# A change to a kernel

A Trainium2 kernel in raw Bass. Each change is traced through the code before it is run; then its result is given, and at the end why.

## The inputs

From the reference program:

~~~python
kernel_name = 'mk_recurrent_d1_jaxref_r4_6749d9'
~~~

The reference program's inputs, by name, type and shape:

~~~text
L0_attn_x: float32 [8, 512, 512]
L0_attn_Wq: float32 [512, 512]
L0_attn_bq: float32 [512]
L0_attn_Wk: float32 [512, 512]
L0_attn_bk: float32 [512]
L0_attn_Wv: float32 [512, 512]
L0_attn_bv: float32 [512]
L0_attn_Wo: float32 [512, 512]
L0_attn_bo: float32 [512]
L0_ffn_SU_ug: float32 [512]
L0_ffn_SU_dp: float32 [2048]
L0_ffn_Wscale_ug: float32 [4096]
L0_ffn_Wscale_dp: float32 [512]
L0_ffn_W_up: float32 [2048, 512]
L0_ffn_W_gate: float32 [2048, 512]
L0_ffn_W_down: float32 [512, 2048]
~~~

## The kernel

This version passes the check below. Parts that the changes do not touch are left out, as marked.

~~~python
from contextlib import ExitStack
import concourse.bass as bass
from concourse import mybir
F32 = mybir.dt.float32
F16 = mybir.dt.float16
BF16 = mybir.dt.bfloat16
I32 = mybir.dt.int32
ALU = mybir.AluOpType
ACT = mybir.ActivationFunctionType
AX_X = mybir.AxisListType.X
REDUCE_MAX = bass.bass_isa.ReduceOp.max
P = 128
CHUNKS, T, D = 8, 512, 512
F = 2048
HEAD_DIM = D // 16
KB = D // P
TB = T // P
NI = F // P
EPS = 1e-5
PAIRS = CHUNKS // 2
FP = NI // 2
QKV_GROUPS = 6
GROUPS = QKV_GROUPS + 2 * FP
LOADS = GROUPS + 2 * (KB + 1)
RING = (1, 2, 3, 4, 0)
X_SCALE = 256.0
TOP, TOP_SUM = 14, 12
TINY, TINY_ROOT = 27, 77
# ... lines 29 to 34 stand in the diff
K, V, Q, O = range(4)
IS_GATE, IS_UP = 3, 4
GATE, UP = 0, 1
HI, LO = 0, 1
B11, B21, B22, T1, T2, T3, T4 = range(7)
B12 = T1
# ... lines 41 to 61 stand in the diff
def tiles_before(p, g):
    return 4 * (p * sum(kind_of(j) in ON_ACT for j in range(GROUPS)) + sum(kind_of(j) in ON_ACT for j in range(g)))
def nth(p, g):
    return GROUPS * (p - 1) + g
def down_of(n):
    e, at = divmod(n - DOWN_FROM, DOWN_EVERY)
# ... lines 68 to 72 left out
def build(nc, x, wk_t, wv_t, wq_t, wo_t, ug_t, down_t, vecs, rows, ident_in, hada_in, out):
# ... lines 74 to 77 left out
    with ExitStack() as ctx_stack:
        def sb(name, shape, dt=F32):
            return ctx_stack.enter_context(nc.sbuf_tensor(name, shape, dt))
        def sem(name):
            return ctx_stack.enter_context(nc.semaphore(name))
# ... lines 83 to 88 left out
        x_ln, t_sums, b12 = work[:, 0:8, :], work[:, 8:12, :], work[:, 12, :]
        ctx = sb("ctx", [P, 9, 512])
        x_res = sb("x_res", [P, TB, 512])
        gate_g = sb("gate_g", [P, 2, 512])
        s_f = sb("s_f", [P, 2, 512])
        row = sb("row", [P, 2, D])
        bo_row, ws_row = row[:, 0, :], row[:, 1, :]
# ... lines 96 to 108 left out
        M_SU, M_GATE, M_UP, M_COEF, M_DOWN = 4, 5, 6, 7, 8
        norms = sb("norms", [P, 2 * NI])
        minus_half = sb("minus_half", [P, 2 * TB])
        ones = sb("ones", [P, 1], BF16)
        pw = sb("pw", [P, NI])
        s_attn, i_attn = sb("s_attn", [P, 4]), sb("i_attn", [P, 4])
        bv_in = sb("bv_in", [P, KB])
        s_ug, i_ug = sb("s_ug", [P, 2]), sb("i_ug", [P, 2])
        su_out = sb("su_out", [P, 2, KB])
        su2, bound = sb("su2", [P, 1]), sb("bound", [P, NI])
        s_h, i_h = sb("s_h", [P, NI]), sb("i_h", [P, NI])
        gate_out, up_out = sb("gate_out", [P, NI]), sb("up_out", [P, NI])
        coef_down = sb("coef_down", [P, NI])
        coef_e = sb("coef_e", [P, NI])
        s_d, i_d = sb("s_d", [P, KB]), sb("i_d", [P, KB])
# ... lines 124 to 129 stand in the diff
        bank = [ctx_stack.enter_context(nc.psum_tensor(f"bank{i}", [P, 512], F32)) for i in range(8)]
        ident_loaded, vec_loaded, hada_loaded = sem("ident_loaded"), sem("vec_loaded"), sem("hada_loaded")
        rows_loaded = sem("rows_loaded")
        x_first_loaded = [sem(f"x_first_loaded{t}") for t in range(2 * TB)]
        x_ln_loaded = [sem(f"x_ln_loaded{c}") for c in range(2)]
        attn_raw_loaded = [sem(f"attn_raw_loaded{m}") for m in range(4)]
        ug_loaded = [sem(f"ug_loaded{i}") for i in range(FP)]
# ... lines 137 to 143 left out
        x_res_loaded = [sem(f"x_res_loaded{t}") for t in range(TB)]
        out_stored = [sem(f"out_stored{t}") for t in range(TB)]
        prep_step = sem("prep_step")
        halves_set, ones_set = sem("halves_set"), sem("ones_set")
        attn_squared, attn_bounded, attn_scaled = sem("attn_squared"), sem("attn_bounded"), sem("attn_scaled")
        squared, normed = sem("squared"), sem("normed")
        norms_read = sem("norms_read")
        max_ready, max_all_ready = sem("max_ready"), sem("max_all_ready")
# ... lines 152 to 159 left out
        var_ready, rstd_ready, xn_ready, xp_done = sem("var_ready"), sem("rstd_ready"), sem("xn_ready"), sem("xp_done")
        b12_copied, x_hi, t_made = sem("b12_copied"), sem("x_hi"), sem("t_made")
        x_read, x_ready = sem("x_read"), sem("x_ready")
        plain_done, product_done = sem("plain_done"), sem("product_done")
# ... lines 164 to 167 left out
        h_made, h_hi, h_ready = sem("h_made"), sem("h_hi"), sem("h_ready")
        quad_done, o_done = sem("quad_done"), sem("o_done")
        z_ready, gate_ready, o_read, out_ready = sem("z_ready"), sem("gate_ready"), sem("o_read"), sem("out_ready")
# ... lines 171 to 183 left out
        def quad(slot):
            return ring[:, slot, :].rearrange("p (e k s n) -> p e k s n", e=KB, k=KB, s=2)
# ... lines 186 to 209 left out
        def wait_taken(eng, p, g, j):
            kind = kind_of(g)
            if kind in ON_ACT:
                eng.wait_ge(act_tiles, tiles_before(p, g) + j + 1)
            elif kind == V:
                eng.wait_ge(kv_made, 8 * p + 4 * (g // 3) + j + 1)
            else:
                eng.wait_ge(h_made, 32 * p + 4 * ((g - QKV_GROUPS) // 2) + j + 1)
        def wait_free(eng, p, g, j):
            if g < 3:
                eng.wait_ge(x_ready, 2 * p + 2)
# ... lines 221 to 229 left out
            else:
                eng.wait_ge(h_ready, 32 * p + 4 * i + j + 1)
        def tile_in(eng, p, g, j):
            if p == 0:
                eng.wait_ge(plain_done, 4 * g + j + 1)
# ... lines 235 to 238 left out
        def _(sp):
# ... lines 240 to 265 left out
            def wait_used(p, n):
                cc, q = divmod(n - GROUPS, KB + 1)
                if n < GROUPS:
                    sp.wait_ge(product_done, 7 * nth(p, n) + 7)
                elif q < KB:
                    sp.wait_ge(quad_done, KB * (2 * p + cc) + q + 1)
                else:
                    sp.wait_ge(o_done, TB * (2 * p + cc + 1))
            def load(p, n):
                slot, q = slot_of(p, n), (n - GROUPS) % (KB + 1)
# ... lines 276 to 278 left out
                elif slot in (3, 4):
                    sp.wait_ge(quad_done, 7 + slot - 3)
                elif slot == 0:
                    sp.wait_ge(o_done, 2 * TB)
# ... lines 283 to 293 left out
                sp.dma_start(ring[:, slot, :], src).then_inc(slot_loaded[slot], 16)
            def load_x(p):
                sp.wait_ge(h_ready, 32 * p)
                for c in range(2):
                    sp.dma_start(x_ln[:, TB * c:TB * c + TB, :], tokens(2 * p + c)).then_inc(x_ln_loaded[c], 16)
            def load_res(c):
                for t in range(TB):
# ... lines 301 to 304 left out
                    sp.dma_start(x_res[:, t, :], x[c, t * P:(t + 1) * P, :]).then_inc(x_res_loaded[t], 16)
            def store(c):
# ... lines 307 to 316 stand in the diff
                if m == K:
                    sp.dma_start(vec[:, :], vecs).then_inc(vec_loaded, 16)
            sp.dma_start(hada[:, :], hada_in).then_inc(hada_loaded, 16)
            sp.dma_start(row[:, :, :], rows.partition_broadcast(P)).then_inc(rows_loaded, 16)
            for i in range(FP):
# ... lines 322 to 324 left out
            for n in range(GROUPS):
                if n >= QKV_GROUPS:
# ... lines 327 to 333 stand in the diff
                        load_down(e + 2)
                if n == GROUPS - 3:
                    sp.wait_ge(flown, FP)
# ... lines 337 to 361 left out
            for t in range(TB):
                sp.wait_ge(out_stored[t], 16 * CHUNKS)
        @block.gpsimd
        def _(pool):
# ... lines 366 to 372 stand in the diff
            def ctx_max_of(p):
                pool.wait_ge(ctx_max_ready, p + 1)
                pool.partition_all_reduce(ctx_max_all[:, :], ctx_max[:, 8:9], P, REDUCE_MAX) \
                    .then_inc(ctx_max_all_ready, 1)
            def down_bound(e):
                pool.wait_ge(d_squared, e + 1)
                all_max(M_DOWN + e, M_DOWN + e + 1).then_inc(d_bounded, 1)
# ... lines 380 to 390 left out
                    pool.dma_start(s_raw.rearrange("p k r n -> p (k r n)"), scr_f[n - QKV_GROUPS, :, :]) \
                        .then_inc(s_loaded, 16)
# ... lines 393 to 414 stand in the diff
                    ctx_max_of(0)
                if n == S_EARLY + 1:
                    rstd_of(1)
            for p in range(1, PAIRS):
                if p > 1:
                    rstd_of(p)
                ctx_max_of(p)
        @block.scalar
        def _(act):
# ... lines 424 to 429 left out
            def first_x_high(a):
                kk, b = FIRST_BLOCKS[a]
                act.wait_ge(xp_done, 4 if a < 4 else 8)
                src = bank[(R_BANK if kk else D_BANK)[FIRST_TOKENS[b]]]
                act.activation(xops[:, kk, HI, b, :], src[:, :], ACT.Copy).then_inc(x_hi, 1)
            def x_high(p, kk):
                n = 2 * p + kk
                act.wait_ge(xp_done, 4 * n + 4)
                if not kk:
                    act.wait_ge(h_ready, 32 * p)
                    if p == 1:
                        act.wait_ge(plain_done, 4 * GROUPS)
# ... lines 442 to 445 left out
                act.activation(b12, bank[R_BANK[2]][:, :], ACT.Copy).then_inc(b12_copied, 1)
                for b, r in ((B11, 0), (B21, 1), (B22, 3)):
                    act.activation(xops[:, kk, HI, b, :], bank[R_BANK[r]][:, :], ACT.Copy).then_inc(x_hi, 1)
            def t_high(p, kk):
                n = 2 * p + kk
                act.wait_ge(t_made, 4 * (n - 2) + 4)
                act.activation(xops[:, kk, HI, T1:T4 + 1, :], t_sums, ACT.Copy).then_inc(x_hi, 1)
            def wait_half_slot(n):
                if n >= 3:
                    act.wait_ge(plain_done, 4 * n - 8)
                    act.wait_ge(piece_stored[n % 3], 16 * (n // 3))
            def attn_high(n):
                m = n % 3
                act.wait_ge(attn_scaled, m + 1)
                wait_half_slot(n)
                act.activation(first_piece(n)[:, HI, :, :, :], attn_rows(raw_attn[m], n // 3), ACT.Copy,
                               scale=s_attn[:, m:m + 1]).then_inc(attn_hi, 1)
# ... lines 463 to 468 left out
            def ug_high(n, second):
                q, k0 = 2 * (n - QKV_GROUPS) + second, 0 if second else 2
                act.wait_ge(fold_done, q + 1)
                if q < 4:
                    act.wait_ge(normed, FP)
# ... lines 474 to 478 left out
                for k in range(2):
                    at, m = slice(256 * k, 256 * k + 256), (n - QKV_GROUPS) % 2
                    last = act.activation(stage(q)[:, at], bank[FOLD_BANK[q % 2]][:, at], ACT.Copy,
                                          scale=su_out[:, m, k0 + k:k0 + k + 1])
                last.then_inc(stage_made, 1)
# ... lines 484 to 487 left out
            def s_high(n):
                act.wait_ge(s_summed, n + 1)
                if n:
                    act.wait_ge(s_stored, 16 * n)
                src = s_sum.rearrange("p o k n -> p (o k n)")
                if n < QKV_GROUPS:
                    last = act.activation(s_out[:, HI, :], src, ACT.Copy, scale=s_attn[:, n % 3:n % 3 + 1])
                else:
                    last = act.activation(s_out[:, HI, :], src, ACT.Copy)
                last.then_inc(s_hi, 1)
# ... lines 498 to 510 left out
            def o_high():
                act.wait_ge(o_scaled, 1)
                act.wait_ge(plain_done, 4 * GROUPS)
                act.wait_ge(piece_stored[0], 16 * 8)
                act.wait_ge(piece_stored[1], 16 * 7)
                act.activation(o_weight(0)[:, :, HI, :], raw_o, ACT.Copy, scale=s_attn[:, O:O + 1]).then_inc(o_hi, 1)
            def copy_p1(p, g):
                act.wait_ge(product_done, 7 * nth(p, g) + 1)
                wait_free(act, p, g, SEED_TILE)
                act.activation(tile(g, SEED_TILE), bank[0][:, :], ACT.Copy).then_inc(p1_copied, 1)
# ... lines 521 to 541 left out
            def hidden_high(p, g, j):
# ... lines 543 to 546 left out
                act.activation(h[:, i, TILE_OF[j], HI, :], tile(g, j), ACT.Copy).then_inc(h_hi, 1)
# ... lines 548 to 558 left out
            def first_group(g):
                for j in range(4):
# ... lines 561 to 567 left out
                    elif g == 1 or (g == 2 and j == 0):
                        square(3 + 4 * (g - 1) + j)
                    if j == 0 and g < 4:
                        attn_high(g + 2)
                    if j in (1, 3) and QKV_GROUPS <= g + 2 < GROUPS:
                        ug_high(g + 2, j // 2)
                    if after[1] == 0:
# ... lines 575 to 582 stand in the diff
                copy_p1(p, g)
                if g:
# ... lines 585 to 587 left out
            def silu_outs(c):
                for t in range(TB):
# ... lines 590 to 601 stand in the diff
            square(1)
            act.wait_ge(vec_loaded, 16)
            for g in range(GROUPS):
                first_group(g)
            late_high(4 * GROUPS - 2)
            late_high(4 * GROUPS - 1)
# ... lines 608 to 618 stand in the diff
            for p in range(1, PAIRS):
                for g in range(GROUPS):
# ... lines 621 to 632 left out
        def _(dve):
# ... lines 634 to 636 left out
                def after(self, ins):
                    self.n += 1
                    ins.then_inc(self.counter, 1)
                    dve.wait_ge(self.counter, self.n)
            prep = Chain(prep_step)
# ... lines 642 to 649 left out
            def root_scale(src, scale, inverse, top, least):
                t = pw[:, 0:src.free_size()]
                prep.after(dve.tensor_scalar(t, src, MARGIN * MARGIN, None, ALU.mult))
                prep.after(dve.tensor_scalar(t.bitcast(I32), t.bitcast(I32), 1, EXPONENT,
                                             ALU.logical_shift_right, ALU.bitwise_and))
                prep.after(dve.tensor_scalar(inverse.bitcast(I32), t.bitcast(I32), float((least - 64) << 23),
                                             float((64 - top) << 23), ALU.max, ALU.add))
                prep.after(dve.tensor_scalar(scale.bitcast(I32), inverse.bitcast(I32), -1.0,
                                             float(254 << 23), ALU.mult, ALU.add))
            def root(t):
                prep.after(dve.tensor_scalar(t.bitcast(I32), t.bitcast(I32), 1, None, ALU.logical_shift_right))
                prep.after(dve.tensor_scalar(t.bitcast(I32), t.bitcast(I32), float(ROOT_BITS), None, ALU.add))
# ... lines 662 to 668 stand in the diff
                        dve.wait_ge(x_ln_loaded[t // TB], 16 * p)
                    last = dve.bn_stats(stats[:, t, :], x_ln[:, t, :])
                prep.after(last)
# ... lines 672 to 690 stand in the diff
                m = 4 * (n - 2)
                r = [bank[b][:, :] for b in R_BANK]
                dve.wait_ge(b12_copied, n - 1)
                dve.wait_ge(x_hi, 4 * n + 1)
                if kk:
                    dve.wait_ge(x_ready, n)
                dve.tensor_tensor(t_sums[:, 0, :], b12, r[0], ALU.subtract).then_inc(t_made, 1)
                dve.tensor_tensor(xops[:, kk, LO, B11, :], r[0], xops[:, kk, HI, B11, :], ALU.subtract)
                dve.wait_ge(x_hi, 4 * n + 3)
                dve.tensor_tensor(t_sums[:, 2, :], r[3], b12, ALU.subtract).then_inc(t_made, 1)
                dve.wait_ge(t_made, m + 1)
                dve.tensor_tensor(t_sums[:, 1, :], r[3], t_sums[:, 0, :], ALU.subtract).then_inc(t_made, 1)
                dve.tensor_tensor(xops[:, kk, LO, B21, :], r[1], xops[:, kk, HI, B21, :], ALU.subtract)
                dve.wait_ge(t_made, m + 3)
                dve.tensor_tensor(t_sums[:, 3, :], r[1], t_sums[:, 1, :], ALU.subtract).then_inc(t_made, 1)
                dve.tensor_tensor(xops[:, kk, LO, B22, :], r[3], xops[:, kk, HI, B22, :], ALU.subtract) \
                    .then_inc(x_read, 1)
            def t_low(p, kk):
# ... lines 709 to 711 left out
                for a in range(2):
                    b = T1 + 2 * a
                    last = dve.tensor_tensor(xops[:, kk, LO, b:b + 2, :], t_sums[:, 2 * a:2 * a + 2, :],
                                             xops[:, kk, HI, b:b + 2, :], ALU.subtract)
                last.then_inc(x_ready, 1)
            def add(p, g, step):
# ... lines 718 to 730 left out
                dve.tensor_tensor(tile(g, to), bank[product][:, :], tile(g, other), ALU.add).then_inc(summed, 1)
# ... lines 732 to 749 left out
            def context(p, g, j):
                fp = g // 3
                if p:
                    dve.wait_ge(o_done, 2 * TB * p)
# ... lines 754 to 757 left out
            def hidden(p, g, j):
# ... lines 759 to 763 left out
                dve.scalar_tensor_tensor(tile(g, j), src, up_out[:, at:at + 1], tile(g - 1, j),
                                         ALU.mult, ALU.mult).then_inc(h_made, 1)
            def hidden_low(p, g, j):
# ... lines 767 to 771 left out
                dve.tensor_tensor(at[:, LO, :], tile(g, j), at[:, HI, :], ALU.subtract).then_inc(h_ready, 1)
# ... lines 773 to 784 left out
            def ctx_absmax(p):
                dve.wait_ge(ctx_made, 8 * p + 8)
                for n in range(8):
                    last = absmax(ctx_max[:, n:n + 1], ctx_f(n))
# ... lines 789 to 793 left out
            def split_ctx(p, n):
# ... lines 795 to 798 left out
                dve.scalar_tensor_tensor(at[:, LO, :], ctx_f(n), s_c[:, 0:1], at[:, HI, :],
                                         ALU.mult, ALU.subtract).then_inc(ctx_split, 1)
            def weight_scale(m):
                dve.wait_ge(attn_bounded, m + 1)
                root_scale(amax_all[:, m:m + 1], s_attn[:, m:m + 1], i_attn[:, m:m + 1], TOP_SUM, TINY_ROOT)
                prep.after(dve.tensor_scalar(i_attn[:, m:m + 1], i_attn[:, m:m + 1], 1.0 / X_SCALE, None, ALU.mult))
                if m == V:
                    dve.wait_ge(vec_loaded, 16)
                    prep.after(dve.tensor_scalar(bv_in[:, :], vec[:, BV:BV + KB], s_attn[:, V:V + 1], X_SCALE,
                                                 ALU.mult, ALU.mult))
                dve.sem_inc(attn_scaled, 1)
            def attn_low(n):
                m = n % 3
                at = first_piece(n)
                dve.wait_ge(attn_hi, n + 1)
                dve.scalar_tensor_tensor(at[:, LO, :, :, :], attn_rows(raw_attn[m], n // 3), s_attn[:, m:m + 1],
                                         at[:, HI, :, :, :], ALU.mult, ALU.subtract).then_inc(piece_made, 1)
            def ug_low(n, second):
# ... lines 817 to 819 left out
                last = dve.tensor_tensor(at[:, LO, :], stage(q), at[:, HI, :], ALU.subtract)
                if second:
                    last.then_inc(piece_made, 1)
            def s_sums(n):
                a11, a12, a21, a22 = (s_raw[:, k:k + 2, r, :] for r in range(2) for k in (0, 2))
                dve.wait_ge(s_loaded, 64 * (n + 1) if n < QKV_GROUPS else 64 * QKV_GROUPS + 16 * (n - QKV_GROUPS + 1))
                if n:
                    dve.wait_ge(s_made, n)
                prep.after(dve.tensor_tensor(s_sum[:, S1, :, :], a21, a22, ALU.add))
                dve.tensor_tensor(s_sum[:, S3, :, :], a11, a21, ALU.subtract)
                prep.after(dve.tensor_tensor(s_sum[:, S2, :, :], s_sum[:, S1, :, :], a11, ALU.subtract))
                dve.tensor_tensor(s_sum[:, S4, :, :], a12, s_sum[:, S2, :, :], ALU.subtract).then_inc(s_summed, 1)
            def s_low(n):
                src = s_sum.rearrange("p o k n -> p (o k n)")
                dve.wait_ge(s_hi, n + 1)
                if n < QKV_GROUPS:
                    m = n % 3
                    last = dve.scalar_tensor_tensor(s_out[:, LO, :], src, s_attn[:, m:m + 1], s_out[:, HI, :],
                                                    ALU.mult, ALU.subtract)
                else:
                    last = dve.tensor_tensor(s_out[:, LO, :], src, s_out[:, HI, :], ALU.subtract)
                last.then_inc(s_made, 1)
            def read_norms():
                dve.wait_ge(normed, FP)
                dve.tensor_scalar(norms[:, :], bank[NORM_BANK][:, 0:2 * NI], MARGIN, TINY_SQUARE,
                                  ALU.mult, ALU.max).then_inc(norms_read, 1)
# ... lines 846 to 849 left out
                dve.tensor_reduce(amax[:, M_GATE:M_UP + 1], norms[:, :].rearrange("p (m i) -> p m i", m=2),
                                  AX_X, ALU.max).then_inc(max_ready, 1)
            def scale_gate_up():
                dve.wait_ge(max_all_ready, 1)
# ... lines 854 to 856 left out
                for m in range(2):
                    last = dve.tensor_scalar(su_out[:, m, :], vec[:, SU_UG:SU_UG + KB], s_ug[:, m:m + 1], None, ALU.mult)
                last.then_inc(su_ready, 1)
            def scale_hidden():
# ... lines 861 to 873 left out
                absmax(amax[:, M_COEF:M_COEF + 1], coef_down[:, :]).then_inc(max_ready, 1)
                dve.sem_inc(coef_ready, 1)
            def fly_rows(i, level):
# ... lines 877 to 889 left out
                last = dve.tensor_tensor(d[:, :, 1, :], a[:, :, 0, :], a[:, :, 1, :], ALU.subtract)
                if level == 0:
                    prep.after(last)
                else:
                    last.then_inc(flown, 1)
            def fly_down_level(e, level):
# ... lines 896 to 910 left out
                last = dve.tensor_tensor(to_high, low, high, ALU.subtract)
                if level < 3:
                    prep.after(last)
                else:
                    last.then_inc(d_flown, 1)
            def scale_down(e):
                at = slice(e, e + 1)
                dve.wait_ge(max_all_ready, 2)
# ... lines 919 to 929 left out
            def take_down(e, j):
                dve.wait_ge(d_folded, 4 * e + j + 1)
                src = bank[DOWN_FOLD_BANK[j % 2]][:, :].rearrange("p (k n) -> p k n", k=KB)
                dve.tensor_tensor(fly_down[:, j, :, :], src,
                                  coef_e[:, KB * j:KB * j + KB].unsqueeze(2).to_broadcast([P, KB, P]),
                                  ALU.mult).then_inc(d_scaled, 1)
            def down_low(e):
                for a in range(2):
# ... lines 938 to 941 left out
                    last = dve.tensor_tensor(at[:, :, :, LO, :], fly_down[:, 2 * a:2 * a + 2, :, :],
                                             at[:, :, :, HI, :], ALU.subtract)
                last.then_inc(d_made, 1)
# ... lines 945 to 947 left out
            def o_scale():
                dve.wait_ge(o_bounded, 1)
                pow2(amax_all[:, O:O + 1], 1.0, s_attn[:, O:O + 1], i_attn[:, O:O + 1])
                prep.after(dve.tensor_scalar(o_in[:, :], i_attn[:, O:O + 1], i_attn[:, V:V + 1], HEAD_DIM ** -0.5,
                                             ALU.mult, ALU.mult))
                dve.sem_inc(o_scaled, 1)
            def o_low():
                at = o_weight(0)
                dve.wait_ge(o_hi, 1)
                dve.scalar_tensor_tensor(at[:, :, LO, :], raw_o, s_attn[:, O:O + 1], at[:, :, HI, :],
                                         ALU.mult, ALU.subtract).then_inc(o_made, 1)
            def gate_argument(c, t):
                dve.wait_ge(quad_done, KB * c + KB)
# ... lines 961 to 984 stand in the diff
                if g == 2 and part == 3:
                    read_norms()
                if g == 3:
                    if part == 1:
                        fly_rows(0, 0)
                    elif part == 2:
                        fly_rows(0, 1)
                        scale_gate_up()
                    elif part == 3:
                        scale_hidden()
                if part == 0 and QKV_GROUPS <= g + 1 < GROUPS:
# ... lines 996 to 998 left out
                if 4 <= g < 2 * FP + 2:
                    if g % 2 == 0 and part == 3:
                        fly_rows(g // 2 - 1, 0)
                    elif g % 2 and part == 0:
                        fly_rows(g // 2 - 1, 1)
                e, at = down_of(4 * g + part)
                if e is not None:
                    if at < 4:
                        fly_down_level(e, at)
                    elif at == SCALE_DOWN_AT:
                        scale_down(e)
                    elif at in TAKE_DOWN_AT:
# ... lines 1011 to 1021 stand in the diff
                    if g:
                        hidden_low(0, g - 1, j)
                    first_weights(g, j)
            def group(p, g):
                if g:
                    add(p, g - 1, 6)
                    use(p, g - 1, 2)
                    hidden_low(p, g - 1, 1)
                add(p, g, 0)
# ... lines 1031 to 1037 left out
                add(p, g, 3)
                add(p, g, 4)
                use(p, g, 0)
                add(p, g, 5)
                use(p, g, 1)
                hidden_low(p, g, 0)
            def last_sums(p):
                add(p, GROUPS - 1, 6)
                use(p, GROUPS - 1, 2)
                hidden_low(p, GROUPS - 1, 1)
                use(p, GROUPS - 1, 3)
                hidden_low(p, GROUPS - 1, 2)
# ... lines 1050 to 1064 stand in the diff
            for g in range(GROUPS):
                first_group(g)
# ... lines 1067 to 1070 left out
            s_sums(S_EARLY)
            o_scale()
            ctx_scale(0)
            s_low(S_EARLY)
            for n in range(4):
                split_ctx(0, n)
            o_low()
            s_sums(S_EARLY + 1)
# ... lines 1079 to 1094 stand in the diff
            for p in range(1, PAIRS):
                for g in range(GROUPS):
                    group(p, g)
                last_sums(p)
# ... lines 1099 to 1109 stand in the diff
                outputs(2 * p)
                if p < PAIRS - 1:
                    x_sums(p + 1, 1)
                    t_low(p + 1, 1)
# ... lines 1114 to 1128 stand in the diff
                    wait_taken(pe, 0, n // 4, n % 4)
            def norm(i):
                pe.wait_ge(squared, i + 1)
                at_squares = squares(i).rearrange("p (m k r n) -> p m k r n", m=2, k=KB, r=2)
                if i == 0:
                    pe.wait_ge(ones_set, 1)
                for m in range(2):
                    for r in range(2):
                        at = m * NI + 8 * r + i
                        for k in range(KB):
                            mm = pe.matmul(bank[NORM_BANK][:, at:at + 1], at_squares[:, m, k, r, :], ones[:, :],
                                           start=(k == 0), stop=(k == KB - 1))
                mm.then_inc(normed, 1)
            def fold(n, second):
# ... lines 1143 to 1145 left out
                if q == 0:
                    pe.wait_ge(hada_loaded, 16)
                    pe.wait_ge(x_ready, 2)
                elif q >= 2:
                    pe.wait_ge(stage_made, q - 1)
                pe.matmul(bank[FOLD_BANK[q % 2]][:, :], hada[:, :],
                          raw_ug[:, i, m, k0:k0 + 2, :].rearrange("p k n -> p (k n)"),
                          start=True, stop=True).then_inc(fold_done, 1)
            def fold_down(e, j):
# ... lines 1155 to 1158 left out
                elif j:
                    pe.wait_ge(norms_read, 1)
                pe.matmul(bank[DOWN_FOLD_BANK[j % 2]][:, :], hada[:, :],
                          raw_down(e)[:, KB * j:KB * j + KB, :].rearrange("p k n -> p (k n)"),
# ... lines 1163 to 1182 stand in the diff
                    e, at = down_of(4 * g + j)
                    if at in FOLD_DOWN_AT:
                        fold_down(e, FOLD_DOWN_AT.index(at))
            def wait_bank(p, g, n):
                if g == 0:
                    if n < 3:
                        pe.wait_ge(z_ready, 8 * p - 4 + n + 2)
                    else:
                        pe.wait_ge(o_read, 8 * p - 4 + n - 2)
                elif n == 0:
# ... lines 1193 to 1195 left out
            def group(p, g):
                slot = slot_of(p, g)
                pe.wait_ge(slot_loaded[slot], 16 * loads_into(p, g))
                if g == 0:
                    pe.wait_ge(x_ready, 2 * p + 2)
                for n, (b, c) in enumerate(PRODUCTS):
                    wait_bank(p, g, n)
                    terms = [(kk, s, xs) for kk in range(2) for s, xs in ((HI, HI), (HI, LO), (LO, HI))]
                    for a, (kk, s, xs) in enumerate(terms):
                        mm = pe.matmul(bank[n][:, :], weight_of(slot, s, b, kk), xops[:, kk, xs, c, :],
# ... lines 1206 to 1214 stand in the diff
                            mm = pe.transpose(to[:, t * P:(t + 1) * P], x_ln[:, TB * c + t, k * P:(k + 1) * P],
                                              ident[:, :])
                            if t == TB - 1:
                                mm.then_inc(xp_done, 1)
            def transposes(p, kk):
                if p == 1 and kk:
                    pe.wait_ge(x_read, 1)
                if kk == 0:
                    pe.wait_ge(xn_ready, 8 * p + 8)
                    if p > 1:
                        pe.wait_ge(summed, 7 * nth(p, 0))
                for r, (c, k) in enumerate(((0, kk), (0, kk + 2), (1, kk), (1, kk + 2))):
                    if kk == (p > 1):
                        pe.wait_ge(o_read, 8 * p - 8 + r + 1)
                    for t in range(TB):
                        mm = pe.transpose(bank[R_BANK[r]][:, t * P:(t + 1) * P],
                                          x_ln[:, TB * c + t, k * P:(k + 1) * P], ident[:, :])
                    mm.then_inc(xp_done, 1)
            def wait_down_bank(c, t):
                p, cc = divmod(c, 2)
                if cc:
                    pe.wait_ge(z_ready, 4 * c - 4 + t + 1)
                elif p == 0:
# ... lines 1238 to 1244 stand in the diff
                    pe.wait_ge(summed, 7 * nth(p, GROUPS - 1) + t - 1)
            def down_quad(c, a):
                p, cc = divmod(c, 2)
                if p == 0:
                    n = KB * cc + a
                    slot, loads = 3 + n % 2, n // 2 + 1
                else:
# ... lines 1252 to 1271 stand in the diff
                n = GROUPS + (KB + 1) * cc + KB
                slot = slot_of(p, n) if p else 0
                if t == 0:
                    pe.wait_ge(ctx_split, 8 * p + 8)
                    if p == 0:
                        pe.wait_ge(o_made, 1)
# ... lines 1278 to 1284 stand in the diff
                    elif p < PAIRS - 1:
                        pe.wait_ge(x_ready, 2 * p + 3 + cc)
                    elif cc == 0:
                        pe.wait_ge(summed, 7 * nth(PAIRS, 0))
                if p == PAIRS - 1 and cc:
                    pe.wait_ge(o_read, 4 * c - 4 + t + 1)
                cols = slice(t * P, (t + 1) * P)
                n = 0
                for f in range(KB):
                    at = ctx_s(4 * (f % 2) + 2 * (f // 2) + cc)
                    for s, ws in ((HI, HI), (HI, LO), (LO, HI)):
                        mm = pe.matmul(bank[R_BANK[t]][:, :], at[:, s, cols], o_weight(slot)[:, f, ws, :],
                                       start=(n == 0), stop=(n == 3 * KB - 1))
                        n += 1
                mm.then_inc(o_done, 1)
# ... lines 1300 to 1321 left out
def kernel(**inputs):
# ... lines 1323 to 1325 left out
    def part(name):
# ... lines 1327 to 1358 left out
~~~

## The check

Each version is built for the chip and then run in the instruction-level simulator with its race detector on. The run must end, and the outputs must be finite and agree with the reference within bounds. A version can fail by a data race, a semaphore race, a deadlock, NaN or inf, wrong values, a read of memory that it has not written, or a refusal by the build. The simulator fills memory that was never written with NaN and refuses most reads of bytes that still belong to an earlier tile. The race detector takes semaphore waits and drains, with what follows from them, as order. Queue order serves between TensorE's matmuls and transposes, except in the row-tile case below; on another engine it does not order a compute instruction's write after an earlier compute instruction's read, whatever the distance. It also counts as data races, when nothing orders them, two engines on one PSUM bank and 32-partition quadrant, reads included; two matmuls from different row tiles of one tiling mode into one bank and quadrant; and two Pool instructions in which different Q7 cores both read or both write the same 16 partitions, the cores being counted from each operand's start partition. A wait on an engine's compute instruction covers its earlier compute instructions. Most reads of SBUF or PSUM bytes last written under another tensor's name are refused, padding included.

## Change 1, to the kernel above

~~~diff
--- before.py
+++ after.py
@@ -29,6 +29,7 @@
 TINY_SQUARE = 2.0 ** -100
 EXPONENT = 0x7F800000
 ROOT_BITS = 127 << 22
+INVERSE_ROOT_BITS, NEWTON_STEPS = 0x5F3759DF, 3
 MARGIN = 1.02
 BK, BV, BQ, SU_UG, SU_DP, WS_GATE, WS_UP = 0, 4, 8, 12, 16, 32, 48
 VECS = 64
@@ -41,21 +42,22 @@
 PLAIN_B = ((B11, B12), (B21, B22))
 S1, S2, S3, S4, A11, A12, A22 = range(7)
 PRODUCTS = ((A11, B11), (S2, T2), (S3, T3), (S1, T1), (A12, B21), (S4, B22), (A22, T4))
-FIRST_BLOCKS = ((0, B11), (0, B21), (1, B11), (1, B21), (0, B12), (0, B22), (1, B12), (1, B22))
+FIRST_BLOCKS = ((0, B12), (0, B22), (1, B12), (1, B22), (0, B11), (0, B21), (1, B11), (1, B21))
+FIRST_CHUNKS = (1, 0)
 FIRST_TOKENS = {B11: 0, B21: 1, B12: 2, B22: 3}
 ROW_OF, CHUNK_OF = (1, 0, 0, 1), (1, 0, 1, 0)
 TILE_OF = tuple(2 * r + c for r, c in zip(ROW_OF, CHUNK_OF))
 SEED_TILE, W_TILE, U_TILE, FIRST_TILE = 1, 2, 3, 0
-PLAIN_BANKS = (0, 1, 2, 3)
+PLAIN_BANKS = (1, 2, 3, 0)
 FOLD_BANK, DOWN_FOLD_BANK, NORM_BANK = (4, 5), (6, 7), 7
 D_BANK = (7, 0, 1, 2)
 R_BANK = (3, 4, 5, 6)
 QUADS = (0, 2, 1, 3)
-DOWN_FROM, DOWN_EVERY = 18, 16
-SCALE_DOWN_AT, FOLD_DOWN_AT, TAKE_DOWN_AT = 4, (6, 8, 10, 12), (8, 10, 12, 14)
-DOWN_HIGH_AT, DOWN_LOW_AT = 14, 15
-S_FROM = 4
-S_EARLY = GROUPS - S_FROM
+DOWN_FROM, DOWN_EVERY = 22, 15
+SCALE_DOWN_AT, FOLD_DOWN_AT, TAKE_DOWN_AT = 4, (5, 7, 9, 11), (7, 9, 11, 13)
+DOWN_HIGH_AT, DOWN_LOW_AT = 13, 14
+S_TILES = (2, 6, 10) + tuple(4 * g + 1 for g in range(6, GROUPS))
+S_EARLY = len(S_TILES)
 def kind_of(g):
     return g % 3 if g < QKV_GROUPS else IS_GATE + (g - QKV_GROUPS) % 2
 ON_ACT = (K, Q, IS_GATE)
@@ -124,6 +126,7 @@
         stats = sb("stats", [P, 2 * TB, 6])
         mean_var = sb("mean_var", [P, 2 * TB, 2])
         var_eps, rstd = sb("var_eps", [P, 2 * TB]), sb("rstd", [P, 2 * TB])
+        newton = sb("newton", [P, 2 * TB])
         ctx_max, ctx_max_all = sb("ctx_max", [P, 9]), sb("ctx_max_all", [P, 1])
         s_c, i_c = sb("s_c", [P, 1]), sb("i_c", [P, 1])
         o_in, o_out = sb("o_in", [P, 1]), sb("o_out", [P, 1])
@@ -307,10 +310,11 @@
                 for t in range(TB):
                     sp.wait_ge(out_ready, 4 * c + t + 1)
                     sp.dma_start(out[c, t * P:(t + 1) * P, :], x_res[:, t, :]).then_inc(out_stored[t], 16)
-            for t in range(2 * TB):
-                sp.dma_start(x_ln[:, t, :], x[t // TB, (t % TB) * P:(t % TB + 1) * P, :]) \
-                    .then_inc(x_first_loaded[t], 16)
-                if t == TB - 1:
+            for c in FIRST_CHUNKS:
+                for t in range(TB):
+                    sp.dma_start(x_ln[:, TB * c + t, :], x[c, t * P:(t + 1) * P, :]) \
+                        .then_inc(x_first_loaded[TB * c + t], 16)
+                if c == FIRST_CHUNKS[0]:
                     sp.dma_start(ident[:, :], ident_in).then_inc(ident_loaded, 16)
             for m, w in ((K, wk_t), (V, wv_t), (Q, wq_t)):
                 sp.dma_start(raw_attn[m], w).then_inc(attn_raw_loaded[m], 16)
@@ -327,7 +331,7 @@
                     store_stage(2 * (n - QKV_GROUPS))
                     store_stage(2 * (n - QKV_GROUPS) + 1)
                 store_piece(n)
-                if n in (9, 13, 17, 21):
+                if n in (10, 13, 17, 21):
                     e = (n - 9) // 4
                     store_down(e)
                     if e < 2:
@@ -366,7 +370,7 @@
             pool.memset(minus_half[:, :], -0.5).then_inc(halves_set, 1)
             pool.wait_ge(halves_set, 1)
             def rstd_of(p):
-                pool.wait_ge(var_ready, p + 1)
+                pool.wait_ge(var_ready, p)
                 pool.tensor_tensor(rstd[:, :], var_eps[:, :], minus_half[:, :], ALU.pow).then_inc(rstd_ready, 1)
             def all_max(a, b):
                 return pool.partition_all_reduce(amax_all[:, a:b], amax[:, a:b], P, REDUCE_MAX)
@@ -393,22 +397,22 @@
             def store_sums(n):
                 pool.wait_ge(s_made, n + 1)
                 pool.dma_start(scr_g[n, :, 2048:4096], half_slot(5)).then_inc(s_stored, 16)
-            rstd_of(0)
             for m in (K, V, Q):
                 pool.wait_ge(attn_squared, m + 1)
                 all_max(m, m + 1).then_inc(attn_bounded, 1)
-            pool.wait_ge(max_ready, 1)
-            all_max(M_SU, M_UP + 1).then_inc(max_all_ready, 1)
-            down_bound(0)
-            pool.wait_ge(max_ready, 2)
-            all_max(M_COEF, M_COEF + 1).then_inc(max_all_ready, 1)
             load_blocks(0)
             for n in range(GROUPS):
                 if n + 1 < GROUPS:
                     load_blocks(n + 1)
                 store_sums(n)
-                if n in (3, 7, 11):
-                    down_bound(n // 4 + 1)
+                if n == 2:
+                    pool.wait_ge(max_ready, 1)
+                    all_max(M_SU, M_UP + 1).then_inc(max_all_ready, 1)
+                    pool.wait_ge(max_ready, 2)
+                    all_max(M_COEF, M_COEF + 1).then_inc(max_all_ready, 1)
+                    down_bound(0)
+                elif n in (5, 9, 13):
+                    down_bound((n - 1) // 4)
                 if n == S_EARLY - 1:
                     pool.wait_ge(o_max_ready, 1)
                     all_max(O, O + 1).then_inc(o_bounded, 1)
@@ -575,8 +579,8 @@
                         square_down(after[0])
                     if at == DOWN_HIGH_AT:
                         down_high(e)
-                    if j == 2 and g >= S_FROM:
-                        s_high(g - S_FROM)
+                    if 4 * g + j - 1 in S_TILES:
+                        s_high(S_TILES.index(4 * g + j - 1))
             def group(p, g):
                 if g:
                     take(p, g - 1, 2)
@@ -590,12 +594,10 @@
                     act.wait_ge(z_ready, 4 * c + t + 1)
                     act.activation(gate_g[:, t % 2, :], gate_g[:, t % 2, :], ACT.Silu).then_inc(gate_ready, 1)
             square_attn(K)
+            attn_high(0)
+            for a in range(8):
+                first_x_high(a)
             square_attn(V)
-            for a in range(6):
-                first_x_high(a)
-            attn_high(0)
-            first_x_high(6)
-            first_x_high(7)
             square_attn(Q)
             attn_high(1)
             square(0)
@@ -608,11 +610,10 @@
             s_high(S_EARLY)
             o_high()
             s_high(S_EARLY + 1)
-            s_high(S_EARLY + 2)
             silu_outs(0)
             x_high(1, 0)
             t_high(1, 0)
-            s_high(S_EARLY + 3)
+            s_high(S_EARLY + 2)
             x_high(1, 1)
             t_high(1, 1)
             silu_outs(1)
@@ -662,7 +663,7 @@
             def absmax(dst, src):
                 return dve.tensor_reduce(dst, src, AX_X, ALU.max, apply_absolute_value=True)
             def ln_stats(p):
-                for t in range(2 * TB):
+                for t in [TB * c + t for c in (range(2) if p else FIRST_CHUNKS) for t in range(TB)]:
                     if p == 0:
                         dve.wait_ge(x_first_loaded[t], 16)
                     elif t % TB == 0:
@@ -672,19 +673,36 @@
                 for t in range(2 * TB):
                     last = dve.bn_aggr(mean_var[:, t, :], stats[:, t, :])
                 prep.after(last)
-                dve.tensor_scalar(var_eps[:, :], mean_var[:, :, 1], EPS, None, ALU.add).then_inc(var_ready, 1)
-            def normalise(p):
-                dve.wait_ge(rstd_ready, p + 1)
+                last = dve.tensor_scalar(var_eps[:, :], mean_var[:, :, 1], EPS, None, ALU.add)
+                if p:
+                    last.then_inc(var_ready, 1)
+                else:
+                    prep.after(last)
+            def first_inverse_root():
+                prep.after(dve.tensor_scalar(newton[:, :].bitcast(I32), var_eps[:, :].bitcast(I32), 1, None,
+                                             ALU.logical_shift_right))
+                prep.after(dve.tensor_scalar(rstd[:, :].bitcast(I32), newton[:, :].bitcast(I32), -1.0,
+                                             float(INVERSE_ROOT_BITS), ALU.mult, ALU.add))
+                for _ in range(NEWTON_STEPS):
+                    prep.after(dve.scalar_tensor_tensor(newton[:, :], rstd[:, :], -0.5, rstd[:, :], ALU.mult, ALU.mult))
+                    prep.after(dve.tensor_tensor(newton[:, :], newton[:, :], var_eps[:, :], ALU.mult))
+                    prep.after(dve.scalar_tensor_tensor(rstd[:, :], newton[:, :], 1.5, rstd[:, :], ALU.add, ALU.mult))
+            def scale_root():
                 prep.after(dve.tensor_scalar(rstd[:, :], rstd[:, :], X_SCALE, None, ALU.mult))
+            def normalise(t):
+                dve.tensor_scalar(x_ln[:, t, :], x_ln[:, t, :], mean_var[:, t, 0:1], rstd[:, t:t + 1],
+                                  ALU.subtract, ALU.mult).then_inc(xn_ready, 1)
+            def normalise_pair(p):
+                dve.wait_ge(rstd_ready, p)
+                scale_root()
                 for t in range(2 * TB):
-                    dve.tensor_scalar(x_ln[:, t, :], x_ln[:, t, :], mean_var[:, t, 0:1], rstd[:, t:t + 1],
-                                      ALU.subtract, ALU.mult).then_inc(xn_ready, 1)
+                    normalise(t)
             def first_x_low(a):
                 kk, b = FIRST_BLOCKS[a]
                 src = bank[(R_BANK if kk else D_BANK)[FIRST_TOKENS[b]]]
                 dve.wait_ge(x_hi, a + 1)
                 last = dve.tensor_tensor(xops[:, kk, LO, b, :], src[:, :], xops[:, kk, HI, b, :], ALU.subtract)
-                if b == B22:
+                if a % 4 == 3:
                     last.then_inc(x_ready, 1)
             def x_sums(p, kk):
                 n = 2 * p + kk
@@ -961,24 +979,33 @@
                 dve.tensor_tensor(gate_g[:, t % 2, :], bank[D_BANK[t]][:, :], ws_row, ALU.mult).then_inc(z_ready, 1)
             def out_scale():
                 prep.after(dve.tensor_scalar(o_out[:, :], i_c[:, :], o_in[:, 0:1], None, ALU.mult))
+            def gated(c, t):
+                dve.wait_ge(o_done, 4 * c + t + 1)
+                if t >= 2:
+                    dve.wait_ge(out_ready, 4 * c + t - 1)
+                dve.scalar_tensor_tensor(s_f[:, t % 2, :], bank[R_BANK[t]][:, :], o_out[:, 0:1], bo_row,
+                                         ALU.mult, ALU.add).then_inc(o_read, 1)
+                dve.wait_ge(o_read, 4 * c + t + 1)
+                dve.wait_ge(gate_ready, 4 * c + t + 1)
+                prep.after(dve.tensor_tensor(s_f[:, t % 2, :], s_f[:, t % 2, :], gate_g[:, t % 2, :], ALU.mult))
+            def residual(c, t):
+                dve.wait_ge(x_res_loaded[t], 16 * (c + 1))
+                dve.tensor_tensor(x_res[:, t, :], x_res[:, t, :], s_f[:, t % 2, :], ALU.add).then_inc(out_ready, 1)
             def outputs(c):
                 if c == 0:
                     for s in range(4):
                         dve.wait_ge(stage_stored[s], 16 * FP)
                 gate_argument(c, 0)
                 gate_argument(c, 1)
-                for t in range(TB):
-                    dve.wait_ge(o_done, 4 * c + t + 1)
-                    dve.scalar_tensor_tensor(s_f[:, t % 2, :], bank[R_BANK[t]][:, :], o_out[:, 0:1], bo_row,
-                                             ALU.mult, ALU.add).then_inc(o_read, 1)
-                    dve.wait_ge(o_read, 4 * c + t + 1)
-                    dve.wait_ge(gate_ready, 4 * c + t + 1)
-                    prep.after(dve.tensor_tensor(s_f[:, t % 2, :], s_f[:, t % 2, :], gate_g[:, t % 2, :], ALU.mult))
-                    if t + 2 < TB:
-                        gate_argument(c, t + 2)
-                    dve.wait_ge(x_res_loaded[t], 16 * (c + 1))
-                    dve.tensor_tensor(x_res[:, t, :], x_res[:, t, :], s_f[:, t % 2, :], ALU.add) \
-                        .then_inc(out_ready, 1)
+                gated(c, 0)
+                gate_argument(c, 2)
+                gated(c, 1)
+                gate_argument(c, 3)
+                residual(c, 0)
+                residual(c, 1)
+                for t in (2, 3):
+                    gated(c, t)
+                    residual(c, t)
             def first_weights(g, part):
                 if part == 0 and g < 4:
                     attn_low(g + 2)
@@ -1011,11 +1038,10 @@
                         take_down(e, TAKE_DOWN_AT.index(at))
                     elif at == DOWN_LOW_AT:
                         down_low(e)
-                if g >= S_FROM:
-                    if part == 1:
-                        s_sums(g - S_FROM)
-                    elif part == 3:
-                        s_low(g - S_FROM)
+                if 4 * g + part in S_TILES:
+                    s_sums(S_TILES.index(4 * g + part))
+                elif 4 * g + part - 2 in S_TILES:
+                    s_low(S_TILES.index(4 * g + part - 2))
             def first_group(g):
                 for j in range(4):
                     use(0, g, j)
@@ -1050,15 +1076,16 @@
                 hidden_low(p, GROUPS - 1, 3)
             dve.memset(ones[:, :], 1.0).then_inc(ones_set, 1)
             ln_stats(0)
-            normalise(0)
-            for a in range(4):
+            first_inverse_root()
+            scale_root()
+            for t in range(TB):
+                normalise(TB * FIRST_CHUNKS[0] + t)
+            weight_scale(K)
+            for t in range(TB):
+                normalise(TB * FIRST_CHUNKS[1] + t)
+            attn_low(0)
+            for a in range(8):
                 first_x_low(a)
-            weight_scale(K)
-            first_x_low(4)
-            first_x_low(5)
-            attn_low(0)
-            first_x_low(6)
-            first_x_low(7)
             weight_scale(V)
             attn_low(1)
             weight_scale(Q)
@@ -1079,16 +1106,14 @@
             for n in range(4, 8):
                 split_ctx(0, n)
             s_low(S_EARLY + 1)
-            s_sums(S_EARLY + 2)
             out_scale()
             ln_stats(1)
-            s_low(S_EARLY + 2)
-            normalise(1)
+            normalise_pair(1)
             outputs(0)
-            s_sums(S_EARLY + 3)
+            s_sums(S_EARLY + 2)
             x_sums(1, 0)
             t_low(1, 0)
-            s_low(S_EARLY + 3)
+            s_low(S_EARLY + 2)
             x_sums(1, 1)
             t_low(1, 1)
             outputs(1)
@@ -1099,11 +1124,11 @@
                 ctx_absmax(p)
                 if p < PAIRS - 1:
                     ln_stats(p + 1)
+                    normalise_pair(p + 1)
                 ctx_scale(p)
                 for n in range(8):
                     split_ctx(p, n)
                 if p < PAIRS - 1:
-                    normalise(p + 1)
                     x_sums(p + 1, 0)
                     t_low(p + 1, 0)
                 out_scale()
@@ -1114,15 +1139,14 @@
                 outputs(2 * p + 1)
         @block.tensor
         def _(pe):
-            def plain_tile(g, j, kks):
+            def plain_tile(g, j):
                 at, r, c = first_piece(g), ROW_OF[j], CHUNK_OF[j]
-                terms = [(kk, dh, s, xs) for kk in kks for dh in range(2) for s, xs in ((HI, HI), (HI, LO), (LO, HI))]
+                terms = [(kk, dh, s, xs) for kk in range(2) for dh in range(2) for s, xs in ((HI, HI), (HI, LO), (LO, HI))]
                 for n, (kk, dh, s, xs) in enumerate(terms):
                     mm = pe.matmul(plain_bank(g, j)[:, :], at[:, s, 2 * dh + kk, r, :],
                                    xops[:, kk, xs, PLAIN_B[dh][c], :],
-                                   start=(n == 0 and kks[0] == 0), stop=(n == len(terms) - 1 and kks[-1] == 1))
-                if kks[-1] == 1:
-                    mm.then_inc(plain_done, 1)
+                                   start=(n == 0), stop=(n == len(terms) - 1))
+                mm.then_inc(plain_done, 1)
             def wait_plain_bank(g, j):
                 n = 4 * g + j - len(PLAIN_BANKS)
                 if n >= 0:
@@ -1163,20 +1187,13 @@
                           start=True, stop=True).then_inc(d_folded, 1)
             def first_group(g):
                 pe.wait_ge(piece_made, g + 1)
-                if g == 0:
-                    for kk in range(2):
-                        pe.wait_ge(x_ready, kk + 1)
-                        for j in range(4):
-                            plain_tile(g, j, (kk,))
-                        if kk == 0:
-                            norm(0)
-                            norm(1)
-                    return
                 for j in range(4):
+                    if g == 0 and j < 2:
+                        pe.wait_ge(x_ready, j + 1)
                     wait_plain_bank(g, j)
-                    plain_tile(g, j, (0, 1))
-                    n = 1 + 4 * (g - 1) + j
-                    if 2 <= n < FP:
+                    plain_tile(g, j)
+                    n = 4 * g + j - (2 if g == 0 else 3)
+                    if (2 if g else 0) <= n < FP:
                         norm(n)
                     if QKV_GROUPS <= g + 2 < GROUPS and j in (0, 2):
                         fold(g + 2, j // 2)
@@ -1206,9 +1223,9 @@
                                        start=(a == 0), stop=(a == 5))
                     mm.then_inc(product_done, 1)
             def first_transposes():
-                for c in range(2):
+                for a, c in enumerate(FIRST_CHUNKS):
                     for t in range(TB):
-                        pe.wait_ge(xn_ready, TB * c + t + 1)
+                        pe.wait_ge(xn_ready, TB * a + t + 1)
                         for k in range(KB):
                             dh, kk = divmod(k, 2)
                             to = bank[(R_BANK if kk else D_BANK)[2 * c + dh]]
@@ -1238,7 +1255,7 @@
                     if t == 0:
                         pe.wait_ge(d_scaled, 16)
                     else:
-                        wait_taken(pe, 0, GROUPS - 1, t - 1)
+                        wait_taken(pe, 0, GROUPS - 1, PLAIN_BANKS.index(D_BANK[t]))
                 elif t == 1:
                     pe.wait_ge(p1_copied, nth(p + 1, 0))
                 elif t > 1:
@@ -1252,20 +1269,21 @@
                     n = GROUPS + (KB + 1) * cc + a
                     slot, loads = slot_of(p, n), loads_into(p, n)
                 pe.wait_ge(slot_loaded[slot], 16 * loads)
-                for b in range(KB):
-                    k = KB * QUADS[a] + b
-                    i, r = k % 8, k // 8
-                    if cc == 0:
-                        pe.wait_ge(h_ready, 32 * p + 4 * i + 4)
-                    w, at = quad(slot)[:, :, b, :, :], h[:, i, 2 * r + cc, :, :]
-                    for t in range(TB):
-                        if a == 0 and b == 0:
-                            wait_down_bank(c, t)
-                        cols = slice(t * P, (t + 1) * P)
-                        for n, (s, ws) in enumerate(((HI, HI), (HI, LO), (LO, HI))):
-                            mm = pe.matmul(bank[D_BANK[t]][:, :], at[:, s, cols], w[:, :, ws, :],
-                                           start=(a == 0 and b == 0 and n == 0),
-                                           stop=(a == KB - 1 and b == KB - 1 and n == 2))
+                for ts in ((0, 1), (2, 3)) if a == 0 else (range(TB),):
+                    for b in range(KB):
+                        k = KB * QUADS[a] + b
+                        i, r = k % 8, k // 8
+                        if cc == 0:
+                            pe.wait_ge(h_ready, 32 * p + 4 * i + 4)
+                        w, at = quad(slot)[:, :, b, :, :], h[:, i, 2 * r + cc, :, :]
+                        for t in ts:
+                            if a == 0 and b == 0:
+                                wait_down_bank(c, t)
+                            cols = slice(t * P, (t + 1) * P)
+                            for n, (s, ws) in enumerate(((HI, HI), (HI, LO), (LO, HI))):
+                                mm = pe.matmul(bank[D_BANK[t]][:, :], at[:, s, cols], w[:, :, ws, :],
+                                               start=(a == 0 and b == 0 and n == 0),
+                                               stop=(a == KB - 1 and b == KB - 1 and n == 2))
                 mm.then_inc(quad_done, 1)
             def out_product(c, t):
                 p, cc = divmod(c, 2)
@@ -1278,7 +1296,7 @@
                     else:
                         pe.wait_ge(slot_loaded[slot], 16 * loads_into(p, n))
                     if p == 0 and cc == 0:
-                        wait_taken(pe, 0, GROUPS - 1, 3)
+                        wait_taken(pe, 0, GROUPS - 1, PLAIN_BANKS.index(R_BANK[0]))
                         pe.wait_ge(stage_made, 4 * FP)
                     elif p == 0:
                         pe.wait_ge(x_ready, 4)
~~~

### Trace

1. The diff, in order.
 - Constants: `INVERSE_ROOT_BITS`, `NEWTON_STEPS = 3`; `FIRST_BLOCKS` reordered, chunk 1 first; `FIRST_CHUNKS = (1, 0)`; `PLAIN_BANKS` (1,2,3,0); down schedule 22/15; `S_TILES`.
 - `newton` [P, 8] fp32 is added.
 - SP: load order, `store_down` at n = 10.
 - Pool: `rstd_of(0)` removed, wait count p; the max reductions move to n == 2; `down_bound` at 5, 9, 13.
 - ACT: `s_high` schedule, start order, tail calls.
 - DVE: Newton root, `normalise(t)`, output split, start order, tail.
 - PE: plain tiles whole, norms, `first_transposes`, `wait_down_bank`, `down_quad` order, `out_product` wait.

2. First transposes. `GROUPS` = 6 + 2·FP = 22 with FP = 8. c = 1 (a = 0) waits `xn_ready` 1..4; DVE normalises tiles 4..7 first, so the counts match. Banks for c = 1 are index 2 + dh: `D_BANK[2]`=0, `R_BANK[2]`=5, `D_BANK[3]`=1, `R_BANK[3]`=6. For c = 0: 7, 3, 0?? `D_BANK` = (7,0,1,2), so D[0]=7, D[1]=0, D[2]=1, D[3]=2. Corrected: c = 1 uses banks 1, 5, 2, 6; c = 0 uses 7, 3, 0, 4. All eight are distinct. `FIRST_BLOCKS` a = 0..3 are B12 (token 2), B22 (token 3) for kk 0 and 1, thus banks 1, 2, 5, 6, matching `xp_done` 4. The rest wait 8. B12 and B22 belong to chunk 1, because `PLAIN_B[dh][c]` gives B12 for dh 0, c 1. Consistent.

3. First plain tiles. `CHUNK_OF` = (1,0,1,0): tile 0 uses c = 1, so B12 and B22 for both kk, which are a = 0..3. `x_ready` now increments at a = 3 and a = 7. Tile j = 0 waits 1; j = 1 waits 2 and is chunk 0. The order closes. Banks: is `plain_bank(g, j)` `bank[PLAIN_BANKS[(4g+j) % 4]]`? Its line is omitted, but the constants and `wait_plain_bank` use `len(PLAIN_BANKS)`. Tile 0 writes bank 1, which held D[2], read by a = 0 on both ACT and DVE. `x_ready` 1 follows a = 3 on DVE, whose `x_hi` wait covers ACT. Tile 1 writes bank 2 after `x_ready` 2: read. Tiles 2 and 3 use 3 and 0: read. No live transpose bank is overwritten.

4. Does `wait_plain_bank(0, j)` return for n < 0? n = j − 4 < 0, so nothing. Norm: g = 0, j = 2, 3 gives n = 0, 1; j = 0, 1 gives −2, −1, excluded by `0 <=`. g = 1: n = 4+j−3 = 1..4 with lower bound 2: 2, 3, 4. g = 2: 5, 6, 7 for j = 0, 1, 2. Old formula: 1+4(g−1)+j = 4g+j−3, same. NORM_BANK 7 held D[0], read before `x_ready` 2, which precedes norm(0). `read_norms` at g = 2, part 3 waits `normed` 8; PE gives it after plain tile g = 2, j = 2. Does PE need anything from DVE after that part? No: bank release for later tiles comes from earlier consumers.

5. ACT squares: `square(3 + 4(g−1) + j)` are unchanged, so norm inputs exist. `square(0)`, `square(1)` follow `attn_high(1)` on ACT; `attn_high(1)` waits `attn_scaled` 2, which DVE raises in `weight_scale(V)` after `first_x_low(7)`, needing `x_hi` 8, issued by ACT earlier. ACT order: `square_attn(K)`, `attn_high(0)` waiting `attn_scaled` 1 from `weight_scale(K)`, which waits `attn_bounded` 1 from Pool, which waits `attn_squared` 1. DVE `normalise` has no wait of its own: the first four calls need DVE work and the loads of x, the last four also stand behind `weight_scale(K)`. `attn_low(0)` waits `attn_hi` 1. Then `first_x_high` waits `xp_done` 4: PE needs normalised tiles. No cycle. Then `square_attn(V)`, Pool bound V, `weight_scale(V)`. Closed.

6. Does removal of Pool's `rstd_of(0)` starve anything? `var_ready` is now incremented only for p ≥ 1, with wait p; `rstd_ready` likewise. `normalise_pair(1)` waits 1. Pool's `rstd_of(1)` comes at `n == S_EARLY + 1`. S_EARLY = `len(S_TILES)` = 3 + 16 = 19. So n = 20: after `store_sums(20)`, waiting `s_made` 21. DVE tail order: `s_sums(19)`, `s_low(19)`, `s_sums(20)`, `s_low(20)`, `out_scale`, `ln_stats(1)`, `normalise_pair(1)`. `s_made` 21 arrives with `s_low(20)`. Then `load_blocks(21)` is before `store_sums(20)`. Good; the last is n = 21, `s_sums(21)`: total 22. ACT `s_high(19)`, (20), (21). Totals agree. `ctx_max_of(0)` placement: the condition is `n == S_EARLY - 1`; `ctx_scale(0)` comes after `o_scale`, before `s_low(19)`. Pool at n = 18 performs O bound and apparently the ctx max; that structure tracks S_EARLY.

7. S_TILES: 2, 6, 10, then 25, 29, …, 85. ACT `s_high` at tile +1; DVE `s_sums` at tile, `s_low` at +2. Tile 2: `s_sums(0)` waits `s_loaded` 64, from Pool `load_blocks(0)`, after three attention bounds. DVE reaches g = 0, part 2 after `weight_scale(Q)`. Fine. `load_blocks(1)` must wait `s_summed` 1, plausible. `s_high(1)` waits `s_stored` 16. For n = 2: `s_made` 3 at tile 12 (g = 3, part 0). Pool at n = 2 first calls `load_blocks(3)`, needing `s_summed` 3 from tile 10 and perhaps folded-piece data; then stores, then waits `max_ready` 1.

8. `scale_gate_up` is at g = 3, part 2 (tile 14), waiting `max_all_ready` 1; its `max_ready` comes from the `tensor_reduce` in `read_norms`, at tile 11. Pool proceeds once `s_made` 3 at tile 12. `s_low(2)` at tile 12 runs in `first_weights` before part 2. Closed. `scale_hidden` at tile 15 raises `max_ready` 2; Pool then raises `max_all_ready` 2. `down_bound(0)` waits `d_squared` 1.

9. Is `d_squared` reachable, and does Pool blocking delay sums? e = 0 starts at tile 22: levels 22..25, ACT squares at about 26 or earlier, `scale_down(0)` at tile 26. Pool is blocked before `load_blocks(4)` until `d_squared` 1. The next sum needing Pool is index 3 at tile 25: `s_sums(3)` needs `load_blocks(3)`, already issued at n = 2 before the block. `s_sums(4)` at tile 29 follows `d_squared` 1. ACT `s_high(3)` at tile 26 needs `s_stored` 48, from `store_sums(2)`, before the block. No cycle. Earlier, `s_raw` holds only one load, consistent.
 For e = 1: starts at 37, scale at 41. Pool `down_bound(1)` after `store_sums(5)`: S_TILES index 5 is 33, `s_low` at 35. Index 6 at tile 37: loaded at n = 5 before the block. Index 7 at tile 41 needs `load_blocks(7)` after `down_bound(1)`. `d_squared` 2 comes from ACT's `square_down(1)` at tile 34, before `d_flown` 2 at tile 40. ACT's square is in the printed `square_down(after[0])` when `after[1] == 0`, three tiles before level 0, `after` being `down_of(4 * g + j + 3)`. DVE tile 41 waits on it; both scale and sums are at 41, with ACT independent of DVE's tile 41 if squaring precedes. `s_high(6)` at ACT tile 38 needs `s_stored` 96, given. Closed. e = 2: tiles 52..66, bound after n = 9 (tile 49, low 51); index 10 at 53, index 11 at 57; d_flown at 55. e = 3: 67..81; bound after n = 13 (tile 65, low 67); index 14 at 69, 15 at 73; flown at 70, scale 71. All before the next dependent load.

10. FOLD at 5,7,9,11, TAKE at 7,9,11,13: `take_down` j at fold +2, as before. Banks 6, 7 alternate; fold j = 2 at 9 follows take 0 at 7. HIGH 13, LOW 14: ACT's `down_high` at 13 waits `d_scaled`; DVE take 3 is at 13 before low. Last e = 3 ends at 81 < 88. Bank 7 after norms: the printed wait `norms_read` under `elif j`. SP `store_down(0)` moves to n = 10: d_made(0) is at tile 36 (g = 9). n = 10's `store_piece` is ready at about the same tile; stores for e = 1 (tile 51, g 12) at n = 13, e = 2 (66, g 16) at 17, e = 3 (81, g 20) at 21. `load_down(2)` follows `store_down(0)` at n = 10; piece 10 is made at about g = 9, so SP is timely. `fly_down_level(2)` at tile 52 waits for it; piece 10 precedes. Closed.

11. `down_of`'s omitted lines bound e below 4; tile 82+ gives e = 4, `at` 0; a bound of four quarters existed since 18 + 64 = 82 < 88 also yielded e = 4. Closed.

12. Newton. `INVERSE_ROOT_BITS` as float(0x5F3759DF): VectorE computes in fp32, giving rounding to 2^6 or 2^7 in bits, harmless seed error. v > 0. Step: newton = −0.5·y²·v, y = (newton + 1.5)·y; three steps converge to fp32. `prep.after` waits each. `newton` is written whole before reading; `rstd` too. Pool writes `rstd` later, after `var_ready` 1, following DVE reads. `bn_aggr` writes in p = 1 versus reads of `mean_var` by `normalise(0)`: long earlier, PE and prep waits through `xn_ready`... DVE own chain waits follow. `ln_stats(2)` on `var_eps`: Pool read is covered by `rstd_ready`.

13. Later pairs: `ln_stats(p+1)`, then `normalise_pair(p+1)` before `ctx_scale(p)`. It waits `rstd_ready` p+1. Pool's loop for p = 1: `ctx_max_of(1)`; for p = 2: `rstd_of(2)`, then `ctx_max_of(2)`. For p = 1, Pool: `ctx_max_of(1)` waits `ctx_max_ready` 2 from `ctx_absmax(1)`, before `ln_stats(2)`. Then `rstd_of(2)` on `var_ready` 2. No cycle. Overwriting `x_ln` for pair p+1: it aliases only `work`, and `load_x` waits `h_ready`. PE transposes wait `xn_ready` 8p+8. Fine.

14. Outputs. `gated(c, 0)`, `gate_argument(c, 2)` writes `gate_g[0]` after the `prep.after` multiply read it. `gated(c, 2)` waits `out_ready` 4c+1 before overwriting `s_f[0]`, read by `residual(c, 0)`: right. `gated(c, 3)` waits 4c+2. For the next c, `gated(c+1, 0)` overwrites `s_f[0]` last read by `residual(c, 2)`, out_ready 4c+3; no wait on it in `gated`. In the old code the following chunk also lacked such a wait explicitly, but was ordered by the chain: t = 3's `prep.after` completion waits cover earlier instructions, t = 2's residual. Now `gated(c, 3)` follows `residual(c, 2)` and also ends in a `prep` wait, covering it. `s_f[1]` was read by `residual(c, 3)`: `gated(c+1, 1)` follows `gated(c+1, 0)`'s prep wait. Closed.

15. PE waits. `wait_down_bank`: D[1]=0, index 3; D[2]=1, index 0; D[3]=2, index 1; `R_BANK[0]`=3, index 2. Last group's tiles j sit in exactly those banks. t = 1 waits for j = 3, covering all; the out wait uses j = 2. `h_ready` waits for `down_quad` with ts (0,1) then (2,3): weights are re-read before `quad_done`, no hazard. Bank t = 2 starts in the second pass, `wait_down_bank` at b = 0. For odd c, `z_ready` 4c−4+t+1 for t = 2, 3: DVE raises them in `gate_argument(c−1, 2/3)`, after `gated(c−1, 0/1)`, which wait `o_done` of chunk c−1, issued by PE before. No deadlock.

16. Forecast: the traced counters balance and each changed bank has a closing wait. The riskiest new access is tile 0 of group 0 writing bank 1 before chunk 0 is read; `pe.wait_ge(x_ready, j + 1)` with the increment at `a % 4 == 3` closes it. Residual risk lies in omitted schedule lines around `square_down` and Pool's `load_blocks`. A pass is expected.

Verdict before the run: it passes the check (chance of passing: 77 in 100).

### Result

The version passed the check.

## Why change 1 passed

A near version failed with a data race:

~~~text
RaceCondition: Single-core race (core 0)
WRITE(gate_g) without proper synchronization with prior op READ(gate_g) which is PE instruction #125, but this WRITE is only synchronized with PE instructions through #112.
Prior Instruction I-6576 :  PE Matmult wait:S[squared]>=2 out=[dt.float32@bank7_set+1:[[512, 128], [1, 1]]] in=[dt.bfloat16@ones_set:[[1, 128], [1, 1]], dt.bfloat16@gate_g_set:[[2048, 128], [1, 128]]] start_tensor_calc=True stop_tensor_calc=False tile_size=(128, 128) tile_position=(0, 0) 
[cut]
~~~

From that version to this one:

~~~diff
--- before.py
+++ after.py
@@ -1194,5 +1194,5 @@
                     plain_tile(g, j)
                     n = 4 * g + j - (2 if g == 0 else 3)
-                    if (g or j >= 2) and n < FP:
+                    if (2 if g else 0) <= n < FP:
                         norm(n)
                     if QKV_GROUPS <= g + 2 < GROUPS and j in (0, 2):
~~~

The passing version runs each norm exactly once. In `first_group`, n is `4 * g + j - (2 if g == 0 else 3)`. Group 0 gives n = 0, 1 at j = 2, 3. Group 1 gives 1, 2, 3, 4, and the two ranges overlap at 1. The guard `(2 if g else 0) <= n < FP` drops that repeat at g = 1, j = 0.

The near version's guard `(g or j >= 2) and n < FP` lets it through, so `norm(1)` is issued a second time. The message fits that call. PE #125 waits `squared` >= 2, which is `pe.wait_ge(squared, i + 1)` with i = 1. Its output starts at column 1 of bank 7, where `m * NI + 8 * r + i` is 1, with start true and stop false. It reads `gate_g`.

The first run of `norm(1)` already incremented `normed`. A later write of `gate_g` is ordered on PE only through #112, so the repeated read stays open. The writer is not named; it is likely a later ACT square reusing the buffer, since the line that places `squares(i)` is left out.

The deciding rule comes from the check: a write needs a wait that covers every earlier read by another engine.

On a chip. No chip run of this version is shown, and a pass in the simulator leaves that open.

The trace in hindsight. The forecast was right. Step 4 decided the case that the near run tests: it ran g = 1 as "1..4 with lower bound 2: 2, 3, 4", which leaves one call for each n from 0 to 7. It did not say that n = 1 would otherwise repeat, and step 16 chose group 0's first write to bank 1 as the riskiest access instead. Step 3 rests on the left-out `plain_bank`; steps 6, 7 and 9 on left-out lines of Pool's loads and of `square_down`; step 10 on a guessed time for piece 10; step 11 on the rest of `down_of`. The pass settles these doubts for the simulator only.

To carry over. When a call schedule is computed from loop indices with a different offset in the first group, list every index it yields across the group boundary. A repeated call reads its buffer again and increments its semaphore again, so waits meant to free that buffer no longer cover the last read.
